# Q/K strip loads and attention-output stores split into two plane halves, with rescaled semaphore counts on SP, PE and DVE

A Trainium2 kernel in raw Bass, reviewed for correctness before it was run.

## The reference

~~~python
import numpy as np
import jax
import jax.numpy as jnp
def _softmax(x, axis=-1):
    return jax.nn.softmax(x, axis=axis)
def _gelu(x):
    return jax.nn.gelu(x, approximate=True)
def _silu(x):
    return jax.nn.silu(x)
def _sigmoid(x):
    return jax.nn.sigmoid(x)
def _layernorm(x, axis=-1, eps=1e-05):
    m = jnp.mean(x, axis=axis, keepdims=True)
    v = jnp.var(x, axis=axis, keepdims=True)
    return (x - m) / jnp.sqrt(v + eps)
def _scatter_add(tgt, idx, src, axis=0):
    return tgt.at[idx].add(src)
def _segment_sum(src, seg, n):
    return jax.ops.segment_sum(src, seg, n)
kernel_name = 'mk_prb_d1_jaxref_r8_0e0523'
def setup_inputs(seed: int=0):
    np.random.seed(seed)
    _w = jnp.asarray
    def _L0_attn_setup():
        import math
        import jax, jax.numpy as jnp
        import numpy as np
        B, T, E, H, L = (2, 256, 128, 16, 128)
        key = jax.random.key(seed)
        ks = jax.random.split(key, 11)
        w = lambda k, shape: jax.random.normal(k, shape, jnp.float32) * 0.02
        return {'x': jax.random.normal(ks[0], (B, T, E), jnp.float32), 'Wq': w(ks[1], (E, E)), 'bq': jnp.zeros((E,), jnp.float32), 'Wk': w(ks[2], (E, E)), 'bk': jnp.zeros((E,), jnp.float32), 'Wv': w(ks[3], (E, E)), 'bv': jnp.zeros((E,), jnp.float32), 'Wl': w(ks[4], (E, L)), 'bl': jnp.zeros((L,), jnp.float32), 'Wo': w(ks[5], (L, E)), 'bo': jnp.zeros((E,), jnp.float32)}
    _L0_attn_in = _L0_attn_setup()
    def _L0_ffn_setup():
        import jax, jax.numpy as jnp
        import numpy as np
        TOP_K = 2
        TEMP = 0.9
        EPS = 1e-05
        B, S, D, F, E = (2, 256, 128, 512, 8)
        def _moe_forward(x, gate_w, gate_b, w1, b1, w2, b2, ln_g, ln_b):
            logits = (x @ gate_w + gate_b) / TEMP
            topk_vals, topk_idx = jax.lax.top_k(logits, TOP_K)
            keep = jax.nn.one_hot(topk_idx, E, dtype=jnp.bool_).any(-2)
            masked = jnp.where(keep, logits, -jnp.inf)
            gate_probs = jax.nn.softmax(masked, axis=-1)
            h = jnp.einsum('bsd,edf->bsef', x, w1) + b1
            h = jax.nn.gelu(h, approximate=False)
            expert_out = jnp.einsum('bsef,efd->bsed', h, w2) + b2
            out = jnp.einsum('bse,bsed->bsd', gate_probs, expert_out)
            mu = out.mean(-1, keepdims=True)
            var = out.var(-1, keepdims=True)
            out = (out - mu) / jnp.sqrt(var + EPS) * ln_g + ln_b
            return out
        key = jax.random.key(seed)
        ks = jax.random.split(key, 4)
        scale_in = 1.0 / np.sqrt(D)
        scale_ff = 1.0 / np.sqrt(F)
        return {'x': jax.random.normal(ks[0], (B, S, D), jnp.float32), 'gate_w': jax.random.normal(ks[1], (D, E), jnp.float32) * scale_in, 'gate_b': jnp.zeros((E,), jnp.float32), 'w1': jax.random.normal(ks[2], (E, D, F), jnp.float32) * scale_in, 'b1': jnp.zeros((E, F), jnp.float32), 'w2': jax.random.normal(ks[3], (E, F, D), jnp.float32) * scale_ff, 'b2': jnp.zeros((E, D), jnp.float32), 'ln_g': jnp.ones((D,), jnp.float32), 'ln_b': jnp.zeros((D,), jnp.float32)}
    _L0_ffn_in = _L0_ffn_setup()
    _d = {'L0_attn_x': _L0_attn_in['x'], 'L0_attn_Wq': _L0_attn_in['Wq'], 'L0_attn_bq': _L0_attn_in['bq'], 'L0_attn_Wk': _L0_attn_in['Wk'], 'L0_attn_bk': _L0_attn_in['bk'], 'L0_attn_Wv': _L0_attn_in['Wv'], 'L0_attn_bv': _L0_attn_in['bv'], 'L0_attn_Wl': _L0_attn_in['Wl'], 'L0_attn_bl': _L0_attn_in['bl'], 'L0_attn_Wo': _L0_attn_in['Wo'], 'L0_attn_bo': _L0_attn_in['bo'], 'L0_ffn_gate_w': _L0_ffn_in['gate_w'], 'L0_ffn_gate_b': _L0_ffn_in['gate_b'], 'L0_ffn_w1': _L0_ffn_in['w1'], 'L0_ffn_b1': _L0_ffn_in['b1'], 'L0_ffn_w2': _L0_ffn_in['w2'], 'L0_ffn_b2': _L0_ffn_in['b2'], 'L0_ffn_ln_g': _L0_ffn_in['ln_g'], 'L0_ffn_ln_b': _L0_ffn_in['ln_b']}
    _x0 = _d['L0_attn_x']
    _d['L0_attn_x'] = jax.random.normal(jax.random.fold_in(jax.random.key(seed), 1), (32, 256, 128), dtype=_x0.dtype)
    del _x0
    return _d
def reference(L0_attn_x, L0_attn_Wq, L0_attn_bq, L0_attn_Wk, L0_attn_bk, L0_attn_Wv, L0_attn_bv, L0_attn_Wl, L0_attn_bl, L0_attn_Wo, L0_attn_bo, L0_ffn_gate_w, L0_ffn_gate_b, L0_ffn_w1, L0_ffn_b1, L0_ffn_w2, L0_ffn_b2, L0_ffn_ln_g, L0_ffn_ln_b):
    def _L0_attn_ref(x, Wq, bq, Wk, bk, Wv, bv, Wl, bl, Wo, bo):
        import math
        import jax, jax.numpy as jnp
        import numpy as np
        B, T, E, H, L = (2, 256, 128, 16, 128)
        b, t, e = x.shape
        hd = e // H
        lhd = L // H
        scale = 1.0 / math.sqrt(hd)
        q = (x @ Wq + bq).reshape(b, t, H, hd).transpose(0, 2, 1, 3)
        k = ((x @ Wk + bk) @ Wl + bl).reshape(b, t, H, lhd).transpose(0, 2, 1, 3)
        v = ((x @ Wv + bv) @ Wl + bl).reshape(b, t, H, lhd).transpose(0, 2, 1, 3)
        attn = jax.nn.softmax(jnp.einsum('bhqd,bhkd->bhqk', q, k) * scale, axis=-1)
        out = jnp.einsum('bhqk,bhkd->bhqd', attn, v)
        out = out.transpose(0, 2, 1, 3).reshape(b, t, L)
        return out @ Wo + bo
    def _L0_ffn_ref(x, gate_w, gate_b, w1, b1, w2, b2, ln_g, ln_b):
        import jax, jax.numpy as jnp
        import numpy as np
        TOP_K = 2
        TEMP = 0.9
        EPS = 1e-05
        B, S, D, F, E = (2, 256, 128, 512, 8)
        def _moe_forward(x, gate_w, gate_b, w1, b1, w2, b2, ln_g, ln_b):
            logits = (x @ gate_w + gate_b) / TEMP
            topk_vals, topk_idx = jax.lax.top_k(logits, TOP_K)
            keep = jax.nn.one_hot(topk_idx, E, dtype=jnp.bool_).any(-2)
            masked = jnp.where(keep, logits, -jnp.inf)
            gate_probs = jax.nn.softmax(masked, axis=-1)
            h = jnp.einsum('bsd,edf->bsef', x, w1) + b1
            h = jax.nn.gelu(h, approximate=False)
            expert_out = jnp.einsum('bsef,efd->bsed', h, w2) + b2
            out = jnp.einsum('bse,bsed->bsd', gate_probs, expert_out)
            mu = out.mean(-1, keepdims=True)
            var = out.var(-1, keepdims=True)
            out = (out - mu) / jnp.sqrt(var + EPS) * ln_g + ln_b
            return out
        return _moe_forward(x, gate_w, gate_b, w1, b1, w2, b2, ln_g, ln_b)
    x = L0_attn_x
    xn = _layernorm(x, axis=-1)
    x = x + _L0_attn_ref(xn, L0_attn_Wq, L0_attn_bq, L0_attn_Wk, L0_attn_bk, L0_attn_Wv, L0_attn_bv, L0_attn_Wl, L0_attn_bl, L0_attn_Wo, L0_attn_bo) + _L0_ffn_ref(xn, L0_ffn_gate_w, L0_ffn_gate_b, L0_ffn_w1, L0_ffn_b1, L0_ffn_w2, L0_ffn_b2, L0_ffn_ln_g, L0_ffn_ln_b)
    return x
_drawn_inputs = setup_inputs
def setup_inputs(seed=0):
    import zlib
    import numpy as np
    out = dict(_drawn_inputs(seed))
    spreads = {'L0_attn_bq': (0.0, 0.8),
     'L0_attn_bk': (0.0, 0.8),
     'L0_attn_bv': (0.0, 0.8),
     'L0_attn_bl': (0.0, 0.552),
     'L0_attn_bo': (0.0, 0.1),
     'L0_ffn_gate_b': (0.0, 0.1),
     'L0_ffn_b1': (0.0, 0.1),
     'L0_ffn_b2': (0.0, 0.1),
     'L0_ffn_ln_g': (1.0, 0.2),
     'L0_ffn_ln_b': (0.0, 0.1)}
    factors = {'L0_attn_Wq': 8.0,
     'L0_attn_Wk': 8.0,
     'L0_attn_Wv': 8.0,
     'L0_attn_Wl': 8.0,
     'L0_attn_Wo': 3.571}
    for name, (base, spread) in spreads.items():
        noise = np.random.default_rng([zlib.crc32(name.encode()), seed]).standard_normal(out[name].shape)
        drawn = base * np.exp(spread * noise) if base else spread * noise
        out[name] = jnp.asarray(drawn.astype(out[name].dtype))
    for name, factor in factors.items():
        out[name] = (out[name] * factor).astype(out[name].dtype)
    return out
~~~

## The kernel before

This version passed the check below.

Parts that the change does not touch are left out, as marked.

~~~python
from contextlib import ExitStack
import numpy as np
import concourse.bass as bass
from concourse import mybir
from concourse.alu_op_type import AluOpType as ALU
F32 = mybir.dt.float32
F32R = mybir.dt.float32r
ACT = mybir.ActivationFunctionType
AX = mybir.AxisListType
P = 128
D = 128
SEQ = 256
BLK = 512
T = BLK // P
H = 16
HD = D // H
PL = H // 4
E = 8
FF = 512
FC = FF // P
NCH = E * FC
EPS = 1e-5
TEMP = 0.9
SCALE = 1.0 / float(np.sqrt(HD))
RING = 10
HRING = 4
LAG = 8
PSLOTS = 2
UNITS = H
MAX0 = 9
NORM_AT = 5
WO_AT = 8
MT_AT = 28
STAGE = 6
DOWN_AT = (-1, -1, -1, 0, 1, 2, 3, 4)
GT_AT = 1
ACCT_AT = 6
XT_AT = 8
QK_AT = 11
UP0_AT = 13
def build(nc, x, wq, bq, wk, bk, wv, bv, wl, wlp, bl, blp, wo, bo, gate_w, gate_b, w1, b1t, w2, b2t,
          ln_g, ln_b, out):
    NB = x.shape[0] * x.shape[1] // BLK
    x_blk = x.rearrange("(b s) (p u) d -> b p s (u d)", s=2, u=2)
    out_blk = out.rearrange("(b s) (p u) d -> b p s (u d)", s=2, u=2)
    with ExitStack() as ctx:
        def sb(name, shape, dt=F32):
            return ctx.enter_context(nc.sbuf_tensor(name, shape, dt))
        def ps(name, shape):
            return ctx.enter_context(nc.psum_tensor(name, shape, F32))
        def sem(name):
            return ctx.enter_context(nc.semaphore(name))
        q_dram = nc.dram_tensor("q_dram", [4, 32, PL, BLK], F32).ap()
        k_dram = nc.dram_tensor("k_dram", [4, 32, PL, BLK], F32).ap()
        m_dram = nc.dram_tensor("m_dram", [4, PL, BLK], F32).ap()
        g_dram = nc.dram_tensor("g_dram", [E, BLK], F32).ap()
        o_dram = nc.dram_tensor("o_dram", [4, 32, PL, BLK], F32).ap()
# ... lines 58 to 81 left out
        xT = sb("xT", [P, 2, BLK], F32R)
        Qs, Ks = sb("Qs", [P, PL, BLK], F32R), sb("Ks", [P, PL, BLK], F32R)
        V1 = sb("V1", [P, T, H, 2 * HD])
        mx = sb("mx", [P, T, H])
        mT = sb("mT", [H, BLK], F32R)
        prob = sb("prob", [P, PSLOTS, 2, BLK])
        o_sb = sb("o_sb", [P, PL, BLK])
        num, den = sb("num", [P, BLK]), sb("den", [P, BLK])
        xres, base = sb("xres", [P, T, D]), sb("base", [P, T, D])
# ... lines 91 to 94 left out
        G = sb("G", [P, E, BLK])
# ... lines 96 to 119 left out
        xT_ps_ready = sem("xT_ps_ready")
        xT_step = sem("xT_step")
        qkvg_ps = sem("qkvg_ps")
        strips_set = sem("strips_set")
        strips_stored = sem("strips_stored")
        qk_split = sem("qk_split")
        v_ready = sem("v_ready")
        z_step = sem("z_step")
        keep_step = sem("keep_step")
        qk_stored = sem("qk_stored")
        qk_loaded = sem("qk_loaded")
        scores_ready = sem("scores_ready")
        max_done = sem("max_done")
        mT_ps_ready = sem("mT_ps_ready")
        mT_ready = sem("mT_ready")
        m_stored = sem("m_stored")
        m_loaded = sem("m_loaded")
        exp_done = sem("exp_done")
        av_done = sem("av_done")
        o_out = sem("o_out")
        o_stored = sem("o_stored")
        o_loaded = sem("o_loaded")
        norm_step = sem("norm_step")
        wo_ps_ready = sem("wo_ps_ready")
        base_ready = sem("base_ready")
        gexp_ready = sem("gexp_ready")
        gate_step = sem("gate_step")
        gT_ps_ready = sem("gT_ps_ready")
        gT_ready = sem("gT_ready")
        g_stored = sem("g_stored")
        g_loaded = sem("g_loaded")
        xT_moved = sem("xT_moved")
        up_done = sem("up_done")
        gelu_done = sem("gelu_done")
        lo_done = sem("lo_done")
        down_done = sem("down_done")
        acc_step = sem("acc_step")
        accT_ps_ready = sem("accT_ps_ready")
        ln2_step = sem("ln2_step")
        rstd2_ready = sem("rstd2_ready")
        fin_step = sem("fin_step")
        out_done = sem("out_done")
        W_SMALL = 16 * 18
        LN1, LN2, ZST, KEEP, GST, NORM = 3, 4, 3, 6, 4, 2
        ACC = 2 * E
        def unit(n):
            return n // 4, n % 2 * 2, n // 2 % 2
        def has_max_unit(n):
            return MAX0 <= n < MAX0 + UNITS
        w1_v = w1.rearrange("e d f -> d e f")
        w2_v = w2.rearrange("e (c p) d -> p (e c) d", p=P)
        halves = [w1_v[:, 0:4, :], w1_v[:, 4:8, :], w2_v[:, 0:16, :], w2_v[:, 16:32, :]]
        block = ctx.enter_context(nc.Block())
        @block.sync
        def _(sp):
            for dst, src in ((cols[:, 0:1], bq), (cols[:, 1:2], bk), (cols[:, 2:3], blp), (bv_col[:, :], bv),
                             (xn[:, 0, :], wq), (xn[:, 1, :], wk), (xn[:, 2, :], wv), (xn[:, 3, :], wl),
                             (xres[:, 0, :], wlp), (wo_sb[:, :], wo), (gw_raw[:, :], gate_w), (b1_sb[:, :], b1t),
                             (b2_sb[:, :], b2t), (gb_bc[:, :], gate_b.partition_broadcast(P)),
                             (xres[:, 1, :], bl.partition_broadcast(P)), (res_bias[:, :], bo.partition_broadcast(P)),
                             (xres[:, 2, :], ln_b.partition_broadcast(P)), (lng_bc[:, :], ln_g.partition_broadcast(P))):
                sp.dma_start(dst, src).then_inc(w_in, 16)
            sp.dma_start(x_sb[:, :, :].rearrange("p (s u) d -> p s (u d)", s=2), x_blk[0]).then_inc(x_in, 16)
            for n in range(2):
                sp.dma_start(G[:, 4 * n:4 * n + 4, :], halves[n]).then_inc(stage_in[n], 16)
            def store_qk():
                for dram, t, src in ((q_dram, q_hl, (0, 0, 1)), (k_dram, k_hl, (0, 1, 0))):
                    for c in range(3):
                        sp.dma_start(dram[:, 8 * c:8 * c + 8, :, :].rearrange("j r g n -> (r g) j n"),
                                     t[:, src[c], :].bitcast(F32)).then_inc(qk_stored, 16)
            def load_qk():
                sp.dma_start(Qs[:, :, :].bitcast(F32), q_dram.rearrange("j r g n -> (j r) g n")).then_inc(qk_loaded, 16)
                sp.dma_start(Ks[:, :, :].bitcast(F32), k_dram.rearrange("j r g n -> (j r) g n")).then_inc(qk_loaded, 16)
            def block_moves(b, x_next, first=False, last=False):
                s = (lambda v: v) if isinstance(b, int) else sp.snap
                w_split, w_qks, w_max = s(b * 4 + 8), s(b * 96 + 192), s(b + 1)
                w_16, w_scores = s(b * 16 + 16), s(b * 2 * UNITS + 2 * UNITS)
                w_olast = s(b * 4 + 4)
                w_acc, w_up, w_xt = s(b * ACC), s(b * NCH), s(b * 2 + 2)
                sp.wait_ge(mT_ready, w_max)
                sp.dma_start(m_dram.rearrange("j g n -> (j g) n"), mT[:, :].bitcast(F32)).then_inc(m_stored, 16)
                sp.wait_ge(m_stored, w_16)
                sp.dma_start(Qs[24:P:32, :, :].bitcast(F32), m_dram).then_inc(m_loaded, 16)
                sp.wait_ge(xn_ready, w_max)
                sp.wait_ge(xres_ready, w_max)
                sp.dma_start(x_sb[:, :, :].rearrange("p (s u) d -> p s (u d)", s=2), x_next).then_inc(x_in, 16)
                if not first:
                    sp.wait_ge(up_done, w_up)
                else:
                    sp.wait_ge(xT_step, w_xt)
                sp.dma_start(xT[:, :, :].bitcast(F32), xT_next[:, :, :].bitcast(F32)).then_inc(xT_moved, 16)
                sp.wait_ge(gT_ready, w_max)
                sp.dma_start(g_dram, gT[:, :]).then_inc(g_stored, 16)
                sp.wait_ge(g_stored, w_16)
                if not first:
                    sp.wait_ge(acc_step, w_acc)
                sp.dma_start(G[:, :, :], g_dram.partition_broadcast(P)).then_inc(g_loaded, 16)
                if not last:
                    sp.wait_ge(qk_split, w_split)
                    store_qk()
                sp.wait_ge(o_out, w_olast)
                sp.dma_start(o_dram.rearrange("j r g n -> (j r) g n"), o_sb[:, :, :]).then_inc(o_stored, 16)
                sp.wait_ge(o_stored, w_16)
                sp.dma_start(num[:, :], o_dram[:, 0:8, :, :].rearrange("j r g n -> (r g) j n")).then_inc(o_loaded, 16)
                sp.dma_start(den[:, :], o_dram[:, 8:16, :, :].rearrange("j r g n -> (r g) j n")).then_inc(o_loaded, 16)
                if not last:
                    sp.wait_ge(qk_stored, w_qks)
                    sp.wait_ge(scores_ready, w_scores)
                    load_qk()
            sp.wait_ge(strips_set, 1)
            sp.dma_start(q_dram.rearrange("j r g n -> (j r) g n"), Ks[:, :, :].bitcast(F32)).then_inc(strips_stored, 16)
            sp.dma_start(k_dram.rearrange("j r g n -> (j r) g n"), Ks[:, :, :].bitcast(F32)).then_inc(strips_stored, 16)
            sp.wait_ge(strips_stored, 32)
            sp.wait_ge(qk_split, 4)
            store_qk()
            sp.wait_ge(qk_stored, 96)
            load_qk()
            block_moves(0, x_blk[1], first=True)
            with sp.Fori(0, NB - 2) as i:
                block_moves(i + 1, x_blk[2:NB][i])
            block_moves(NB - 1, x_blk[NB - 1], last=True)
        @block.gpsimd
        def _(pool):
            nc.gpsimd.memset(ident[:, :], 0.0)
            nc.gpsimd.memset(before[:, :, :], 1.0)
            nc.gpsimd.memset(half[:, :], -0.5).then_inc(const_ready, 1)
            pool.wait_ge(const_ready, 1)
            nc.gpsimd.affine_select(out=ident[:, :], in_=ident[:, :], compare_op=ALU.not_equal, fill=1.0,
                                    base=0, pattern=[[-1, P]], channel_multiplier=1).then_inc(const_ready, 1)
            nc.gpsimd.affine_select(out=before[:, :, :], in_=before[:, :, :], compare_op=ALU.is_gt, fill=0.0,
                                    base=0, pattern=[[1, E], [-1, E]], channel_multiplier=0).then_inc(const_ready, 1)
            pool.wait_ge(const_ready, 3)
            def rstd_of(b):
                pool.wait_ge(ln1_step, b * LN1 + 3)
                nc.gpsimd.tensor_tensor(rstd[:, :], vare[:, :], half[:, :], ALU.pow).then_inc(rstd_ready, 1)
            def residual(b, first):
                if not first:
                    pool.wait_ge(base_ready, b)
                pool.wait_ge(x_in, b * 16 + 16)
                nc.gpsimd.tensor_tensor(xres[:, :, :], x_sb[:, :, :], res_bias[:, :].unsqueeze(1).broadcast_to((P, T, D)),
                                        ALU.add).then_inc(xres_ready, 1)
            def low_part(b, n):
                pool.wait_ge(gelu_done, b * 2 * NCH + 2 * n + 2)
                if n >= RING:
                    pool.wait_ge(down_done, b * NCH + n - RING + 1)
                nc.gpsimd.tensor_tensor(h_lo[:, n % RING, :], h[:, n % HRING, :], h_hi[:, n % RING, :].bitcast(F32),
                                        ALU.subtract).then_inc(lo_done, 1)
            def rstd2_of(b):
                pool.wait_ge(ln2_step, b * LN2 + 3)
                nc.gpsimd.tensor_tensor(rstd2[:, :], vare2[:, :], half[:, :], ALU.pow).then_inc(rstd2_ready, 1)
            def result(b):
                pool.wait_ge(ln2_step, b * LN2 + 4)
                nc.gpsimd.tensor_tensor(fin[:, :, :], fin[:, :, :], lng_bc[:, :].unsqueeze(1).broadcast_to((P, T, D)),
                                        ALU.mult).then_inc(fin_step, 1)
                pool.wait_ge(fin_step, b * 2 + 1)
                nc.gpsimd.tensor_tensor(fin[:, :, :], fin[:, :, :], base[:, :, :], ALU.add).then_inc(fin_step, 1)
            pool.sem_inc(out_done, 16)
            pool.wait_ge(small_ready, 1)
            rstd_of(0)
            residual(0, True)
            rstd_of(1)
            with pool.Fori(0, NB - 1) as i:
                for n in range(NCH):
                    low_part(i, n)
                    if n == WO_AT + 1:
                        residual(i + 1, False)
                rstd_of(i + 2)
                rstd2_of(i)
                result(i)
            for n in range(NCH):
                low_part(NB - 1, n)
            rstd2_of(NB - 1)
            result(NB - 1)
        @block.scalar
        def _(act):
# ... lines 295 to 298 left out
            def softmax_exp(b, n):
                act.wait_ge(scores_ready, b * 2 * UNITS + UNITS + n + 1)
                if n >= PSLOTS:
                    act.wait_ge(av_done, b * UNITS + n - PSLOTS + 1)
                nc.scalar.activation(prob[:, n % PSLOTS], s_ps[:, n % 2], ACT.Exp, scale=SCALE).then_inc(exp_done, 1)
            def gelu(b, n, stage_free):
# ... lines 305 to 313 left out
            def softmax_phase(b):
                gate_exp(b)
                for n in range(UNITS):
                    softmax_exp(b, n)
            def store_out(b):
# ... lines 319 to 335 left out
        def _(dve):
            def setup():
# ... lines 338 to 341 left out
                def stepped():
                    dve.wait_ge(dve_const, count[0])
                nc.vector.memset(Ks[:, :, :].bitcast(F32), -1.0).then_inc(strips_set, 1)
                nc.vector.memset(up_ps[:, :, :], 0.0)
                step(nc.vector.memset(V1[:, :, :, HD:2 * HD], 1.0))
# ... lines 347 to 368 left out
            def split_w(n):
                stage = G[:, 4 * (n % 2):4 * (n % 2) + 4, :].rearrange("p a (b c) -> p (a b) c", c=P)
                hi, lo = ((w1_hi, w1_lo), (w2_hi, w2_lo))[n // 2]
                at = slice(16 * (n % 2), 16 * (n % 2) + 16)
                dve.wait_ge(stage_in[n % 2], 16 * (n // 2) + 16)
                nc.vector.tensor_copy(hi[:, at, :], stage).then_inc(w_hi_done, 1)
# ... lines 375 to 398 left out
                if not first:
                    dve.wait_ge(xT_moved, b * 16)
                nc.vector.tensor_copy(xT_next[:, 0, :], b_ps).then_inc(xT_step, 1)
                dve.wait_ge(xT_step, b * 2 + 1)
                nc.vector.tensor_tensor(xT_next[:, 1, :], b_ps, xT_next[:, 0, :].bitcast(F32),
                                        ALU.subtract).then_inc(xT_step, 1)
            def split_qk(b):
                for m, (ps_, bias, hl) in enumerate(((a_ps, cols[:, 0:1], q_hl), (b_ps, cols[:, 3:4], k_hl))):
                    dve.wait_ge(qkvg_ps, b * 4 + m + 1)
                    nc.vector.tensor_scalar(hl[:, 0, :], ps_, bias, None, ALU.add).then_inc(qk_split, 1)
                    dve.wait_ge(qk_split, b * 4 + 2 * m + 1)
                    nc.vector.scalar_tensor_tensor(hl[:, 1, :], ps_, bias, hl[:, 0, :].bitcast(F32), ALU.add,
                                                   ALU.subtract).then_inc(qk_split, 1)
            def take_v(b, first):
                dve.wait_ge(qkvg_ps, b * 4 + 3)
                nc.vector.tensor_tensor(V1[:, :, :, 0:HD], a_ps.rearrange("p (t h d) -> p t h d", t=T, h=H),
                                        v_bias[:, :].rearrange("p (h d) -> p h d", h=H).unsqueeze(1).broadcast_to((P, T, H, HD)),
                                        ALU.add).then_inc(v_ready, 1)
            def take_logits(b):
                dve.wait_ge(qkvg_ps, b * 4 + 4)
                nc.vector.tensor_tensor(z[:, :, :], b_ps[:, 0:T * E].rearrange("p (t e) -> p t e", t=T),
                                        gb_bc[:, :].unsqueeze(1).broadcast_to((P, T, E)), ALU.add).then_inc(z_step, 1)
                dve.wait_ge(z_step, b * ZST + 1)
                nc.vector.tensor_reduce(gmax[:, :], z[:, :, :], axis=AX.X, op=ALU.max).then_inc(keep_step, 1)
                mine = z[:, :, :].unsqueeze(3).broadcast_to((P, T, E, E))
                other = z[:, :, :].unsqueeze(2).broadcast_to((P, T, E, E))
                nc.vector.tensor_tensor(cmp_a[:, :, :, :], other, mine, ALU.is_equal).then_inc(keep_step, 1)
                nc.vector.tensor_tensor(cmp_b[:, :, :, :], other, mine, ALU.is_gt).then_inc(keep_step, 1)
                dve.wait_ge(keep_step, b * KEEP + 2)
                nc.vector.tensor_tensor(cmp_a[:, :, :, :].rearrange("p t e f -> p t (e f)"),
                                        cmp_a[:, :, :, :].rearrange("p t e f -> p t (e f)"),
                                        before[:, :, :].rearrange("p e f -> p (e f)").unsqueeze(1).broadcast_to((P, T, E * E)),
                                        ALU.mult).then_inc(keep_step, 1)
                dve.wait_ge(keep_step, b * KEEP + 4)
                nc.vector.tensor_tensor(cmp_a[:, :, :, :], cmp_a[:, :, :, :], cmp_b[:, :, :, :], ALU.add).then_inc(keep_step, 1)
                dve.wait_ge(keep_step, b * KEEP + 5)
                nc.vector.tensor_reduce(keep[:, :, :], cmp_a[:, :, :, :], axis=AX.X, op=ALU.add).then_inc(keep_step, 1)
                nc.vector.tensor_tensor(z[:, :, :], z[:, :, :], gmax[:, :].unsqueeze(2).broadcast_to((P, T, E)),
                                        ALU.subtract).then_inc(z_step, 1)
                dve.wait_ge(keep_step, b * KEEP + 6)
                nc.vector.tensor_scalar(keep[:, :, :], keep[:, :, :], 1.5, None, ALU.is_lt).then_inc(z_step, 1)
            def take_max(b, n):
                g, j, s = unit(n)
                dve.wait_ge(scores_ready, b * 2 * UNITS + n + 1)
                heads = slice(4 * j + g, 4 * j + g + 5, 4)
                nc.vector.tensor_reduce(mx[:, 2 * s:2 * s + 2, heads].rearrange("p u j -> p j u"),
                                        s_ps[:, n % 2].rearrange("p j (u k) -> p j u k", u=2),
                                        axis=AX.X, op=ALU.max).then_inc(max_done, 1)
            def take_mT(b, first):
                dve.wait_ge(mT_ps_ready, b + 1)
                if not first:
                    dve.wait_ge(m_stored, b * 16)
                nc.vector.tensor_copy(mT[:, :], mT_ps).then_inc(mT_ready, 1)
            def gates(b):
                dve.wait_ge(gexp_ready, b + 1)
                nc.vector.tensor_tensor(gexp[:, :, :], gexp[:, :, :], keep[:, :, :], ALU.mult).then_inc(gate_step, 1)
                dve.wait_ge(gate_step, b * GST + 1)
                nc.vector.tensor_reduce(gsum[:, :], gexp[:, :, :], axis=AX.X, op=ALU.add).then_inc(gate_step, 1)
                dve.wait_ge(gate_step, b * GST + 2)
                nc.vector.reciprocal(gsum[:, :], gsum[:, :]).then_inc(gate_step, 1)
                dve.wait_ge(gate_step, b * GST + 3)
                nc.vector.tensor_tensor(gate[:, :, :], gexp[:, :, :], gsum[:, :].unsqueeze(2).broadcast_to((P, T, E)),
                                        ALU.mult).then_inc(gate_step, 1)
            def take_gT(b, first):
                dve.wait_ge(gT_ps_ready, b + 1)
                if not first:
                    dve.wait_ge(g_stored, b * 16)
                nc.vector.tensor_copy(gT[:, :], up_ps[0:E, 1, :]).then_inc(gT_ready, 1)
            def take_o(b, g, first):
                dve.wait_ge(av_done, b * UNITS + 4 * g + 4)
                if g == 0 and not first:
                    dve.wait_ge(o_stored, b * 16)
                nc.vector.tensor_copy(o_sb[:, g, :], up_ps[:, g % 2, :]).then_inc(o_out, 1)
            def attn_norm(b):
                dve.wait_ge(o_loaded, b * 32 + 32)
                nc.vector.reciprocal(den[:, :], den[:, :]).then_inc(norm_step, 1)
                dve.wait_ge(norm_step, b * NORM + 1)
                nc.vector.tensor_tensor(num[:, :], num[:, :], den[:, :], ALU.mult).then_inc(norm_step, 1)
            def attn_add(b):
                dve.wait_ge(wo_ps_ready, b + 1)
                dve.wait_ge(xres_ready, b + 1)
                dve.wait_ge(lo_done, b * NCH + 1)
                nc.vector.tensor_tensor(base[:, :, :], b_ps.rearrange("p (t d) -> p t d", t=T), xres[:, :, :],
                                        ALU.add).then_inc(base_ready, 1)
            def gate_y(b, e):
                if e == 0:
                    dve.wait_ge(g_loaded, b * 16 + 16)
                dve.wait_ge(down_done, b * NCH + FC * (e + 1))
                if e >= 2:
                    dve.wait_ge(acc_step, b * ACC + 2 * e - 1)
                dst = accT[:, :] if e == 0 else y_g[:, :]
                nc.vector.scalar_tensor_tensor(dst, y_ps[:, e % 2, :], b2_sb[:, e:e + 1], G[:, e, :], ALU.add, ALU.mult).then_inc(acc_step, 1)
            def add_y(b, e):
                if e == 0:
                    return
                dve.wait_ge(acc_step, b * ACC + 2 * e)
                nc.vector.tensor_tensor(accT[:, :], accT[:, :], y_g[:, :], ALU.add).then_inc(acc_step, 2 if e == E - 1 else 1)
            def ln2_stats(b):
                dve.wait_ge(accT_ps_ready, b + 1)
                norm_stats(b, lambda t: a_ps[:, t * D:(t + 1) * D], stats2, mv2, vare2, ln2_step, LN2)
            def ln2_apply(b):
                dve.wait_ge(rstd2_ready, b + 1)
                dve.wait_ge(out_done, b * 16 + 16)
                for t in range(T):
                    last = nc.vector.tensor_scalar(fin[:, t, :], a_ps[:, t * D:(t + 1) * D], mv2[:, t, 0:1],
                                                   rstd2[:, t:t + 1], ALU.subtract, ALU.mult)
                last.then_inc(ln2_step, 1)
            setup()
            ln1_stats(0)
            ln1_apply(0)
            take_xT(0, True)
            split_qk(0)
            take_v(0, True)
            take_logits(0)
            for n in range(4):
                split_w(n)
            for n in range(UNITS):
                take_max(0, n)
            take_mT(0, True)
            gates(0)
            take_gT(0, True)
            ln1_stats(1)
            ln1_apply(1)
            take_o(0, 0, True)
            take_o(0, 1, True)
            take_xT(1, False)
            take_o(0, 2, True)
            split_qk(1)
            take_o(0, 3, True)
            with dve.Fori(0, NB - 1) as i:
                for n in range(NCH):
                    if n == 1:
                        take_v(i + 1, False)
                        take_logits(i + 1)
                    if n == NORM_AT:
                        attn_norm(i)
                    if n == WO_AT:
                        attn_add(i)
                    if n > LAG and (n - LAG) % FC == 0:
                        gate_y(i, (n - LAG) // FC - 1)
                    if has_max_unit(n):
                        take_max(i + 1, n - MAX0)
                    if n > LAG and (n - LAG) % FC == 0:
                        add_y(i, (n - LAG) // FC - 1)
                    if n == MT_AT:
                        take_mT(i + 1, False)
                gate_y(i, E - 3)
                add_y(i, E - 3)
                gates(i + 1)
                gate_y(i, E - 2)
                add_y(i, E - 2)
                take_gT(i + 1, False)
                ln1_stats(i + 2)
                take_o(i + 1, 0, False)
                gate_y(i, E - 1)
                add_y(i, E - 1)
                ln1_apply(i + 2)
                ln2_stats(i)
                take_o(i + 1, 1, False)
                ln2_apply(i)
                take_xT(i + 2, False)
                take_o(i + 1, 2, False)
                split_qk(i + 2)
                take_o(i + 1, 3, False)
            last_b = NB - 1
            attn_norm(last_b)
            attn_add(last_b)
            for e in range(E):
                gate_y(last_b, e)
                add_y(last_b, e)
            ln2_stats(last_b)
            ln2_apply(last_b)
        @block.tensor
        def _(pe):
            def split_product(dst, w_hi, w_lo, m_hi, m_lo, first=True, last=True):
                nc.tensor.matmul(dst, w_hi, m_hi, start=first, stop=False)
                nc.tensor.matmul(dst, w_lo, m_hi, start=False, stop=False)
                return nc.tensor.matmul(dst, w_hi, m_lo, start=False, stop=last)
            def setup():
                pe.wait_ge(const_ready, 3)
                pe.wait_ge(w_in, W_SMALL)
                nc.tensor.transpose(a_ps[:, 0:D], xn[:, 1, :], ident[:, :])
                nc.tensor.transpose(a_ps[:, D:2 * D], xn[:, 2, :], ident[:, :]).then_inc(setup_pe, 1)
                pe.wait_ge(dve_const, 4)
                nc.tensor.matmul(b_ps[:, 0:D], base[:, 1, :], xres[:, 0, :], start=True, stop=True)
                nc.tensor.matmul(b_ps[:, D:2 * D], base[:, 2, :], xn[:, 3, :], start=True, stop=True)
                nc.tensor.matmul(b_ps[:, 2 * D:3 * D], base[:, 0, :], xn[:, 3, :], start=True, stop=True)
                nc.tensor.matmul(b_ps[:, 3 * D:3 * D + 1], xres[:, 0, :], cols[:, 1:2], start=True, stop=True).then_inc(setup_pe, 1)
                pe.wait_ge(small_ready, 1)
            def make_xT(b, b_ps_used=None):
                if b_ps_used is not None:
                    pe.wait_ge(*b_ps_used)
                pe.wait_ge(xn_ready, b + 1)
                for t in range(T):
                    last = nc.tensor.transpose(b_ps[:, t * P:(t + 1) * P], xn[:, t, :], ident[:, :])
                last.then_inc(xT_ps_ready, 1)
            def make_qk(b, a_ps_used=None):
                pe.wait_ge(xT_step, b * 2 + 2)
                if a_ps_used is not None:
                    pe.wait_ge(*a_ps_used)
                split_product(a_ps, wq_hi[:, :], wq_lo[:, :], xT_next[:, 0, :], xT_next[:, 1, :]).then_inc(qkvg_ps, 1)
                split_product(b_ps, wk_hi[:, :], wk_lo[:, :], xT_next[:, 0, :], xT_next[:, 1, :]).then_inc(qkvg_ps, 1)
            def make_v_logits(b):
                pe.wait_ge(qk_split, b * 4 + 2)
                for t in range(T):
                    tok = slice(t * P, (t + 1) * P)
                    last = split_product(a_ps[:, tok], xT_next[:, 0, tok], xT_next[:, 1, tok], wv_hi[:, :], wv_lo[:, :])
                last.then_inc(qkvg_ps, 1)
                pe.wait_ge(qk_split, b * 4 + 4)
                for t in range(T):
                    tok = slice(t * P, (t + 1) * P)
                    last = split_product(b_ps[:, t * E:(t + 1) * E], xT_next[:, 0, tok], xT_next[:, 1, tok], gw_hi[:, :], gw_lo[:, :])
                last.then_inc(qkvg_ps, 1)
            def max_scores(b, n):
                g, j, s = unit(n)
                if n == 0:
                    pe.wait_ge(qk_loaded, b * 32 + 32)
                if n >= 2:
                    pe.wait_ge(max_done, b * UNITS + n - 1)
                for u in range(2):
                    for d in range(2):
                        rows = slice(32 * (j + d), 32 * (j + d) + 24)
                        last = nc.tensor.matmul(s_ps[:, n % 2, d, u * SEQ:(u + 1) * SEQ],
                                                Qs[rows, g, s * SEQ + u * P:s * SEQ + (u + 1) * P],
                                                Ks[rows, g, s * SEQ:(s + 1) * SEQ], start=True, stop=True)
                last.then_inc(scores_ready, 1)
            def make_mT(b):
                pe.wait_ge(max_done, b * UNITS + UNITS)
                for t in range(T):
                    last = nc.tensor.transpose(mT_ps[:, t * P:(t + 1) * P], mx[:, t, :], ident[:, :])
                last.then_inc(mT_ps_ready, 1)
            def soft_scores(b, n):
                g, j, s = unit(n)
                if n == 0:
                    pe.wait_ge(m_loaded, b * 16 + 16)
                if n >= 2:
                    pe.wait_ge(exp_done, b * UNITS + n - 1)
                for u in range(2):
                    for d in range(2):
                        rows = slice(32 * (j + d), 32 * (j + d) + 25)
                        last = nc.tensor.matmul(s_ps[:, n % 2, d, u * SEQ:(u + 1) * SEQ],
                                                Ks[rows, g, s * SEQ + u * P:s * SEQ + (u + 1) * P],
                                                Qs[rows, g, s * SEQ:(s + 1) * SEQ], start=True, stop=True)
                last.then_inc(scores_ready, 1)
            def weigh(b, n):
                g, j, s = unit(n)
                if n == 4:
                    pe.wait_ge(gT_ready, b + 1)
                if n % 4 == 0 and g >= 2:
                    pe.wait_ge(o_out, b * PL + g - 1)
                pe.wait_ge(exp_done, b * UNITS + n + 1)
                for u in range(2):
                    for d in range(2):
                        rows = slice(32 * (j + d), 32 * (j + d) + 2 * HD)
                        last = nc.tensor.matmul(up_ps[rows, g % 2, s * SEQ:(s + 1) * SEQ], V1[:, 2 * s + u, 4 * (j + d) + g, :],
                                                prob[:, n % PSLOTS, d, u * SEQ:(u + 1) * SEQ], start=u == 0, stop=u == 1)
                last.then_inc(av_done, 1)
            def make_gT(b):
                pe.wait_ge(gate_step, b * GST + 4)
                for t in range(T):
                    last = nc.tensor.transpose(up_ps[0:E, 1, t * P:(t + 1) * P], gate[:, t, :], ident[:, :])
                last.then_inc(gT_ps_ready, 1)
            def attn_out(b, b_ps_used):
                pe.wait_ge(norm_step, b * NORM + 2)
                pe.wait_ge(*b_ps_used)
                for t in range(T):
                    last = nc.tensor.matmul(b_ps[:, t * D:(t + 1) * D], num[:, t * P:(t + 1) * P], wo_sb[:, :],
                                            start=True, stop=True)
                last.then_inc(wo_ps_ready, 1)
            def up(b, n):
                if n == 0:
                    pe.wait_ge(xT_moved, b * 16 + 16)
                if n < 2:
                    pe.wait_ge(o_out, b * PL + PL - 1 + n)
                else:
                    pe.wait_ge(gelu_done, b * 2 * NCH + 2 * n - 2)
                split_product(up_ps[:, n % 2, :], w1_hi[:, n, :], w1_lo[:, n, :], xT[:, 0, :], xT[:, 1, :]).then_inc(up_done, 1)
            def down(b, n, a_ps_used=None):
                e, c = n // FC, n % FC
                pe.wait_ge(lo_done, b * NCH + n + 1)
                if n == 0:
                    pe.wait_ge(*a_ps_used)
                if c == 0 and e == 1:
                    pe.wait_ge(base_ready, b + 1)
                if c == 0 and e >= 2:
                    pe.wait_ge(acc_step, b * ACC + max(1, 2 * (e - 2)))
                split_product(y_ps[:, e % 2, :], w2_hi[:, n, :], w2_lo[:, n, :], h_hi[:, n % RING, :], h_lo[:, n % RING, :],
                              first=c == 0, last=c == FC - 1).then_inc(down_done, 1)
# ... lines 687 to 691 left out
            def softmax_phase(b, former=None):
# ... lines 693 to 698 left out
                soft_scores(b, 1)
                for n in range(UNITS):
                    if n + 2 < UNITS:
                        soft_scores(b, n + 2)
                    weigh(b, n)
# ... lines 704 to 719 left out
            make_v_logits(0)
            for n in range(UNITS):
                max_scores(0, n)
            make_mT(0)
# ... lines 724 to 749 left out
def kernel(**inputs):
# ... lines 751 to 753 left out
    a = {n: np.ascontiguousarray(v) for n, v in inputs.items()}
    chan = np.arange(D).reshape(4, PL, HD).transpose(2, 1, 0).reshape(-1)
    laid = {
        "x": a["L0_attn_x"],
# ... lines 758 to 770 left out
    for name, v in laid.items():
        v = np.ascontiguousarray(v)
        arrays["in_" + name] = v
        args.append(nc.dram_tensor("in_" + name, v.shape, _mybir.dt.from_np(v.dtype), kind="ExternalInput").ap())
    out = nc.dram_tensor("out", a["L0_attn_x"].shape, _mybir.dt.float32, kind="ExternalOutput").ap()
# ... lines 776 to 779 left out
~~~

## The change

The reload of the Q and K strips is cut into two halves by plane `g`, so that the max-score matmuls on planes 0 and 1 can start while planes 2 and 3 are still loading. The attention output is likewise stored in two halves, the first as soon as `take_o` has delivered planes 0 and 1. That store overlaps the remaining evacuations. The counts of `qk_loaded` and `o_stored` double per block, and the waits on PE, DVE and SP are rescaled to match.

~~~diff
--- before.py
+++ after.py
@@ -187,15 +187,19 @@
                     for c in range(3):
                         sp.dma_start(dram[:, 8 * c:8 * c + 8, :, :].rearrange("j r g n -> (r g) j n"),
                                      t[:, src[c], :].bitcast(F32)).then_inc(qk_stored, 16)
             def load_qk():
-                sp.dma_start(Qs[:, :, :].bitcast(F32), q_dram.rearrange("j r g n -> (j r) g n")).then_inc(qk_loaded, 16)
-                sp.dma_start(Ks[:, :, :].bitcast(F32), k_dram.rearrange("j r g n -> (j r) g n")).then_inc(qk_loaded, 16)
+                for planes in (slice(0, PL // 2), slice(PL // 2, PL)):
+                    for strips, dram in ((Qs, q_dram), (Ks, k_dram)):
+                        sp.dma_start(strips[:, planes, :].bitcast(F32),
+                                     dram[:, :, planes, :].rearrange("j r g n -> (j r) g n")).then_inc(qk_loaded, 16)
+            def store_o(planes):
+                sp.dma_start(o_dram[:, :, planes, :].rearrange("j r g n -> (j r) g n"), o_sb[:, planes, :]).then_inc(o_stored, 16)
             def block_moves(b, x_next, first=False, last=False):
                 s = (lambda v: v) if isinstance(b, int) else sp.snap
                 w_split, w_qks, w_max = s(b * 4 + 8), s(b * 96 + 192), s(b + 1)
                 w_16, w_scores = s(b * 16 + 16), s(b * 2 * UNITS + 2 * UNITS)
-                w_olast = s(b * 4 + 4)
+                w_ohalf, w_olast, w_o2 = s(b * 4 + 2), s(b * 4 + 4), s(b * 32 + 32)
                 w_acc, w_up, w_xt = s(b * ACC), s(b * NCH), s(b * 2 + 2)
                 sp.wait_ge(mT_ready, w_max)
                 sp.dma_start(m_dram.rearrange("j g n -> (j g) n"), mT[:, :].bitcast(F32)).then_inc(m_stored, 16)
                 sp.wait_ge(m_stored, w_16)
@@ -213,14 +217,16 @@
                 sp.wait_ge(g_stored, w_16)
                 if not first:
                     sp.wait_ge(acc_step, w_acc)
                 sp.dma_start(G[:, :, :], g_dram.partition_broadcast(P)).then_inc(g_loaded, 16)
+                sp.wait_ge(o_out, w_ohalf)
+                store_o(slice(0, PL // 2))
                 if not last:
                     sp.wait_ge(qk_split, w_split)
                     store_qk()
                 sp.wait_ge(o_out, w_olast)
-                sp.dma_start(o_dram.rearrange("j r g n -> (j r) g n"), o_sb[:, :, :]).then_inc(o_stored, 16)
-                sp.wait_ge(o_stored, w_16)
+                store_o(slice(PL // 2, PL))
+                sp.wait_ge(o_stored, w_o2)
                 sp.dma_start(num[:, :], o_dram[:, 0:8, :, :].rearrange("j r g n -> (r g) j n")).then_inc(o_loaded, 16)
                 sp.dma_start(den[:, :], o_dram[:, 8:16, :, :].rearrange("j r g n -> (r g) j n")).then_inc(o_loaded, 16)
                 if not last:
                     sp.wait_ge(qk_stored, w_qks)
@@ -466,9 +472,9 @@
                 nc.vector.tensor_copy(gT[:, :], up_ps[0:E, 1, :]).then_inc(gT_ready, 1)
             def take_o(b, g, first):
                 dve.wait_ge(av_done, b * UNITS + 4 * g + 4)
                 if g == 0 and not first:
-                    dve.wait_ge(o_stored, b * 16)
+                    dve.wait_ge(o_stored, b * 32)
                 nc.vector.tensor_copy(o_sb[:, g, :], up_ps[:, g % 2, :]).then_inc(o_out, 1)
             def attn_norm(b):
                 dve.wait_ge(o_loaded, b * 32 + 32)
                 nc.vector.reciprocal(den[:, :], den[:, :]).then_inc(norm_step, 1)
@@ -611,9 +617,11 @@
                 last.then_inc(qkvg_ps, 1)
             def max_scores(b, n):
                 g, j, s = unit(n)
                 if n == 0:
-                    pe.wait_ge(qk_loaded, b * 32 + 32)
+                    pe.wait_ge(qk_loaded, b * 64 + 32)
+                if n == UNITS // 2:
+                    pe.wait_ge(qk_loaded, b * 64 + 64)
                 if n >= 2:
                     pe.wait_ge(max_done, b * UNITS + n - 1)
                 for u in range(2):
                     for d in range(2):
~~~

## The check

The check is the build for the chip, then a run in the instruction-level simulator with its race detector on. The run must end, and the outputs must be finite and agree with the reference within bounds. The ways it can end:

A. it passes
B. a data race: two accesses to the same memory (SBUF, PSUM or DRAM) that nothing orders, a PSUM bank conflict among them
C. a semaphore race: a wait that different increments can meet, or an increment or clear that is not ordered with a wait and can change what the wait sees
D. deadlock or hang: instructions wait on each other for ever, whether the build finds the cycle, the simulator stops, or the run times out
E. NaN or inf turns up in an output or on the way
F. wrong values: finite, but they differ from the reference by more than the check allows
G. a read of memory that was never written or still holds another tile's data, or an access out of bounds
H. the build refuses the kernel: no space, an operand or instruction that the hardware rules do not allow, or a check of the builder such as low-precision accumulation
I. the chip stops the program with an error

## The review, before the run

**`qk_loaded`: least trusted.** `load_qk` now issues four DMAs in the order Qs[0:2], Ks[0:2], Qs[2:4], Ks[2:4]. Each does `.then_inc(qk_loaded, 16)`, and SP waits for nothing between them. At its first unit PE does `pe.wait_ge(qk_loaded, b * 64 + 32)` and then reads planes 0 of Qs and Ks.

For b = 0 the semaphore starts at 0 and four increments of 16 are outstanding. The value 32 is meant to say "the first two have landed". It is equally met by Qs[0:2] plus Qs[2:4], by the two second-half loads, or by 8 engine completions from each of the four. The Trainium skill's DMA page (DMA: Bandwidth & Descriptors) states that completion is not FIFO per issuing engine. It also says that DMAs in flight on one semaphore can fill each other's count, and asks for one semaphore per in-flight slot.

No line orders the second pair behind the first. The same happens on every trip: after the previous block's 64 have arrived, `b*64 + 32` again falls in the middle of four unordered increments. Ks[0:2] may still be landing when `max_scores(b, 0)` reads it.

In the version before, two DMAs gave 32 and the wait was for all 32, so no order mattered. The other shown counts over several outstanding DMAs also wait for the full sum: `w_in` for `W_SMALL`, `qk_stored` for 96, `o_loaded` for 32. The weight halves in flight together use separate `stage_in[n]`. The new 32 is the only partial wait over concurrent DMAs in the code shown.

**Second half.** `if n == UNITS // 2` waits for `b*64 + 64`, the full sum, which is unambiguous. `unit(n)` gives g = n // 4, so units 0–7 use planes 0 and 1, and units 8–15 use planes 2 and 3. The plane split is right.

**Qs/Ks overwrite.** `load_qk` still follows `wait_ge(scores_ready, w_scores)`, which covers all 32 score groups of the block. The m-row write into `Qs[24:P:32]` follows `mT_ready`. That follows all 16 maxima, hence the wait for 64. Safe.

**q_dram/k_dram reuse.** The next `store_qk` waits for `qk_split` of a later block. DVE does that split after `take_max` of unit 15, hence after all four loads. Safe.

**`o_stored`.** There are two stores per block, 32 in all. SP waits for `w_o2 = b*32 + 32`, and `take_o(b, 0)` waits for `b*32`. Both are full sums, and the first half of block b is issued only after `o_out` reaches `b*4 + 2`, later than that DVE wait. Safe.

**`o_sb`.** The first store reads planes 0 and 1 while DVE writes planes 2 and 3, which are disjoint bytes.

**`o_dram`.** The early store could meet the previous block's loads into `num` and `den`. But `attn_norm(b-1)` waits for `o_loaded` and precedes `take_o(b, 0)` in DVE order, so `o_out` at `b*4 + 2` covers it. The two stores write disjoint planes, and both precede the loads through `w_o2`.

**Deadlock.** SP now waits for `b*4 + 2` before `qk_split >= b*4 + 8`. DVE runs `take_o(b, 1)` before `split_qk(b+1)`, so the new wait asks for nothing later than the old one did. The x load, the `xT` move and the G load are all issued before it. No cycle.

**Shapes and numerics.** `(j r)` still merges after slicing g, each side is 128 × 2 × 512, and no dtype changes. The arithmetic is untouched. Two more `snap` values on SP should fit.

The values could well come out right in a run where the loads happen to finish in order. The race detector should still object to the wait for 32. The alternative report is a data race on Qs or Ks.

A 13%, B 10%, C 72%, D 1%, E 0.5%, F 1%, G 1%, H 1%, I 0.5%.

Forecast: C

## The result

The version failed with a semaphore race.

~~~text
SemaphoreRace: PE (I-1747) waits for semaphore $124 qk_loaded >= 32, which can be met by SP (I-85) (incremented it to 16), SP (I-86) (incremented it to 32) and also by SP (I-87) (incremented it to 48), SP (I-88) (incremented it to 64): on hardware the wait may pass after either.
~~~

## The repair

A later version passed the same check. Against the failing version:

~~~diff
--- before.py
+++ after.py
@@ -121,19 +121,19 @@
         xT_step = sem("xT_step")
         qkvg_ps = sem("qkvg_ps")
         strips_set = sem("strips_set")
         strips_stored = sem("strips_stored")
         qk_split = sem("qk_split")
         v_ready = sem("v_ready")
         z_step = sem("z_step")
         keep_step = sem("keep_step")
         qk_stored = sem("qk_stored")
-        qk_loaded = sem("qk_loaded")
+        qk_loaded = [sem("qk_loaded0"), sem("qk_loaded1")]
         scores_ready = sem("scores_ready")
         max_done = sem("max_done")
         mT_ps_ready = sem("mT_ps_ready")
         mT_ready = sem("mT_ready")
         m_stored = sem("m_stored")
         m_loaded = sem("m_loaded")
         exp_done = sem("exp_done")
         av_done = sem("av_done")
         o_out = sem("o_out")
@@ -182,22 +182,22 @@
             sp.dma_start(x_sb[:, :, :].rearrange("p (s u) d -> p s (u d)", s=2), x_blk[0]).then_inc(x_in, 16)
             for n in range(2):
                 sp.dma_start(G[:, 4 * n:4 * n + 4, :], halves[n]).then_inc(stage_in[n], 16)
             def store_qk():
                 for dram, t, src in ((q_dram, q_hl, (0, 0, 1)), (k_dram, k_hl, (0, 1, 0))):
                     for c in range(3):
                         sp.dma_start(dram[:, 8 * c:8 * c + 8, :, :].rearrange("j r g n -> (r g) j n"),
                                      t[:, src[c], :].bitcast(F32)).then_inc(qk_stored, 16)
             def load_qk():
-                for planes in (slice(0, PL // 2), slice(PL // 2, PL)):
+                for side, planes in enumerate((slice(0, PL // 2), slice(PL // 2, PL))):
                     for strips, dram in ((Qs, q_dram), (Ks, k_dram)):
                         sp.dma_start(strips[:, planes, :].bitcast(F32),
-                                     dram[:, :, planes, :].rearrange("j r g n -> (j r) g n")).then_inc(qk_loaded, 16)
+                                     dram[:, :, planes, :].rearrange("j r g n -> (j r) g n")).then_inc(qk_loaded[side], 16)
             def store_o(planes):
                 sp.dma_start(o_dram[:, :, planes, :].rearrange("j r g n -> (j r) g n"), o_sb[:, planes, :]).then_inc(o_stored, 16)
             def block_moves(b, x_next, first=False, last=False):
                 s = (lambda v: v) if isinstance(b, int) else sp.snap
                 w_split, w_qks, w_max = s(b * 4 + 8), s(b * 96 + 192), s(b + 1)
                 w_16, w_scores = s(b * 16 + 16), s(b * 2 * UNITS + 2 * UNITS)
                 w_ohalf, w_olast, w_o2 = s(b * 4 + 2), s(b * 4 + 4), s(b * 32 + 32)
                 w_acc, w_up, w_xt = s(b * ACC), s(b * NCH), s(b * 2 + 2)
                 sp.wait_ge(mT_ready, w_max)
@@ -612,21 +612,21 @@
                 last.then_inc(qkvg_ps, 1)
                 pe.wait_ge(qk_split, b * 4 + 4)
                 for t in range(T):
                     tok = slice(t * P, (t + 1) * P)
                     last = split_product(b_ps[:, t * E:(t + 1) * E], xT_next[:, 0, tok], xT_next[:, 1, tok], gw_hi[:, :], gw_lo[:, :])
                 last.then_inc(qkvg_ps, 1)
             def max_scores(b, n):
                 g, j, s = unit(n)
                 if n == 0:
-                    pe.wait_ge(qk_loaded, b * 64 + 32)
+                    pe.wait_ge(qk_loaded[0], b * 32 + 32)
                 if n == UNITS // 2:
-                    pe.wait_ge(qk_loaded, b * 64 + 64)
+                    pe.wait_ge(qk_loaded[1], b * 32 + 32)
                 if n >= 2:
                     pe.wait_ge(max_done, b * UNITS + n - 1)
                 for u in range(2):
                     for d in range(2):
                         rows = slice(32 * (j + d), 32 * (j + d) + 24)
                         last = nc.tensor.matmul(s_ps[:, n % 2, d, u * SEQ:(u + 1) * SEQ],
                                                 Qs[rows, g, s * SEQ + u * P:s * SEQ + (u + 1) * P],
                                                 Ks[rows, g, s * SEQ:(s + 1) * SEQ], start=True, stop=True)
                 last.then_inc(scores_ready, 1)
~~~

## Why

The fault is the pair formed by the new `load_qk` and the wait `pe.wait_ge(qk_loaded, b * 64 + 32)` in `max_scores`.

`load_qk` issues four loads back to back: Qs planes 0–1, Ks planes 0–1, Qs planes 2–3, Ks planes 2–3. Each ends in `.then_inc(qk_loaded, 16)`, and SP waits for nothing between them. All four may therefore be in flight at once on one semaphore.

The message gives the value the semaphore reaches after each of SP's four increments: 16, 32, 48, 64. They start from zero, so these are the four loads of the first `load_qk()`, the one SP runs before `block_moves(0, ...)`. The PE wait is for 32, and `b * 64 + 32` is 32 only for b = 0, so it is the wait at the head of `max_scores(0, 0)`. SP's first two increments (I-85, I-86) are the ones meant to meet it. I-87 and I-88 are the second-half loads. No line orders them after the first two have landed, so they can supply part of the 32. The wait then proves nothing definite about planes 0 and 1 of Qs and Ks, which units 0–7 read next.

The arithmetic repeats in later blocks. After b full rounds the semaphore stands at 64b, and `b * 64 + 32` is again half of four unordered increments. The message names only the first block.

The version before had two loads per block and waited for `b * 32 + 32`, the sum of both. A full sum cannot be met early, whatever the order of arrival. The change kept one semaphore but began to wait for part of what was outstanding on it.

Two parts of the repair work together. `qk_loaded = [sem("qk_loaded0"), sem("qk_loaded1")]` with `.then_inc(qk_loaded[side], 16)` gives each half its own count of 2 × 16 per block. The waits become `pe.wait_ge(qk_loaded[0], b * 32 + 32)` before unit 0 and `pe.wait_ge(qk_loaded[1], b * 32 + 32)` before unit `UNITS // 2`. Each wait is now for the full sum of what may be outstanding on its semaphore.

The next block's loads cannot add early either. SP issues them only after `sp.wait_ge(scores_ready, w_scores)`, and PE reaches that count only after passing both waits. This is a cure rather than a silencing: PE's read of planes 0–1 is now ordered after exactly the two loads that write them, and the overlap the change wanted is kept.

The split of the output store has nothing to do with the fault. `store_o`, `w_ohalf`, `w_o2` and the DVE wait `dve.wait_ge(o_stored, b * 32)` are not changed by the repair diff, and the repaired version passed with them. The waits on `o_stored` are for whole multiples of 32, the sum of both stores. The wait for 64 at `UNITS // 2` was also a full sum and sound; it changed only because its semaphore was split.

Waiting for `b * 64 + 64` already at unit 0 should also remove the race, at the price of the overlap (not run).

The evidence does not settle whether any bytes were read too early in the failing run, or whether a data race on Qs or Ks would have been reported next. Only the semaphore race is shown.

## On a chip

Yes, by the Trainium skill's page "DMA: Bandwidth & Descriptors", which says that several engines count into the semaphore independently and that two DMAs in flight on one semaphore let a wait pass before the earlier one has landed, with stale data seen on trn2. Here 8 engines that have finished their share of all four loads already give 8 × 4 = 32 while the other 8 may still owe Ks or Qs bytes of planes 0–1, so the max-score matmuls could read bytes that these loads have yet to replace. No chip run of this kernel is shown.

## The review in hindsight

The review named the fault and its letter. The deciding step was to count what may be outstanding when PE waits: four increments of 16 against a wait for 32, with "No line orders the second pair behind the first." It then set this against the other shown counts over several outstanding DMAs, which wait for the full sum. That contrast separated the harmless `o_stored` split from the faulty `qk_loaded` split, and the passing repair bears it out.

One detail is loose. The review says 32 is "equally met by" Qs[0:2] plus Qs[2:4], or by the two second-half loads. All four loads have 128 partitions outermost, issue from SP and so, by the skill's account of how engines are chosen, use the same 16 engines. Each engine's increment lands only after its earlier writes. On that account, a full count from either second-half load would imply that both first-half loads had landed. The danger on a chip is a mixture of partial counts, such as the one the review lists last, 8 engine completions from each of the four. The checker's message counts in whole DMAs, so the forecast does not suffer.

## What to carry to other kernels

When one transfer is split so that a consumer can start on the first part, list every DMA that may be in flight on the semaphore at the moment of the wait. If the wait is for less than the sum of their increments, issue order does not say which of them met it. Give each part that is waited for separately its own semaphore and wait for its full sum. Then check that the next trip's increments cannot start before the wait has passed.
